# A change to a kernel

A Trainium2 kernel in raw Bass. Each change is traced through the code before it is run; then its result is given, and at the end why.

## The inputs

From the reference program:

~~~python
kernel_name = 'mk_metaformer_d4_conv_nchw256_r4_2789e0'
~~~

The reference program's inputs, by name, type and shape:

~~~text
x: float32 [4, 64, 16, 16]
L0_conv_W: float32 [64, 64]
L0_conv_b: float32 [64]
L0_ffn_Wr: float32 [64, 8]
L0_ffn_br: float32 [8]
L0_ffn_W1: float32 [8, 64, 128]
L0_ffn_b1: float32 [8, 128]
L0_ffn_W2: float32 [8, 128, 64]
L0_ffn_b2: float32 [8, 64]
L0_ffn_gamma: float32 [64]
L0_ffn_beta: float32 [64]
L1_conv_w1: float32 [64, 64, 1, 1]
L1_conv_b1: float32 [64]
L1_conv_w3: float32 [64, 64, 3, 3]
L1_conv_b3: float32 [64]
L1_conv_w5: float32 [64, 64, 5, 5]
L1_conv_b5: float32 [64]
L1_conv_wq: float32 [32, 64, 1, 1]
L1_conv_bq: float32 [32]
L1_conv_wk: float32 [32, 64, 1, 1]
L1_conv_bk: float32 [32]
L1_conv_wv: float32 [64, 64, 1, 1]
L1_conv_bv: float32 [64]
L1_conv_sigma: float32 []
L1_conv_ca_w1: float32 [4, 64, 1, 1]
L1_conv_ca_w2: float32 [64, 4, 1, 1]
L1_conv_sa_w: float32 [1, 2, 7, 7]
L1_conv_tail_w: float32 [64, 128, 1, 1]
L1_conv_tail_b: float32 [64]
L1_ffn_Wg: float32 [64, 8]
L1_ffn_bg: float32 [8]
L1_ffn_W1: float32 [8, 64, 256]
L1_ffn_b1: float32 [8, 256]
L1_ffn_W2: float32 [8, 256, 64]
L1_ffn_b2: float32 [8, 64]
L2_conv_conv_w: float32 [64, 256]
L2_conv_gamma: float32 [64]
L2_conv_beta: float32 [64]
L2_ffn_gate_w: float32 [64, 8]
L2_ffn_gate_b: float32 [8]
L2_ffn_W1: float32 [8, 64, 128]
L2_ffn_b1: float32 [8, 128]
L2_ffn_W2: float32 [8, 128, 64]
L2_ffn_b2: float32 [8, 64]
L3_conv_Wk: float32 [64, 64]
L3_conv_bk: float32 [64]
L3_conv_Wq: float32 [64, 64]
L3_conv_bq: float32 [64]
L3_conv_Wv: float32 [64, 64]
L3_conv_bv: float32 [64]
L3_conv_Wr: float32 [64, 64]
L3_conv_br: float32 [64]
L3_conv_w_dw: float32 [64, 2]
L3_ffn_gate_w: float32 [64, 8]
L3_ffn_gate_b: float32 [8]
L3_ffn_W1: float32 [8, 64, 128]
L3_ffn_b1: float32 [8, 128]
L3_ffn_W2: float32 [8, 128, 64]
L3_ffn_b2: float32 [8, 64]
~~~

## The kernel

This version passes the check below. Parts that the changes do not touch are left out, as marked.

~~~python
import math
import numpy as np
import concourse.bass as bass
from concourse import mybir
from contextlib import ExitStack
BATCH, CH, SIDE = 4, 64, 16
PIX = SIDE * SIDE
HALVES, INNER = 2, BATCH // 2
PART = HALVES * CH
COLS = INNER * PIX
TILES = COLS // 128
EXPERTS, TOP_K = 8, 2
HIDDEN = [128, 256, 128, 128]
# ... lines 14 to 16 left out
LN_EPS = [1e-6, 1e-5, 1e-5, 1e-6, 1e-5, 1e-6, 1e-5, 1e-6, 1e-5]
# ... lines 18 to 33 left out
        at, spans[pack] = 0, {}
# ... lines 35 to 39 left out
def metaformer(nc, a):
    F32, F16, BF16 = mybir.dt.float32, mybir.dt.float16, mybir.dt.bfloat16
    ALU, ACT, AX = mybir.AluOpType, mybir.ActivationFunctionType, mybir.AxisListType.X
    mm, tr = nc.tensor.matmul, nc.tensor.transpose
    act = nc.scalar.activation
    V, G = nc.vector, nc.gpsimd
    SPANS, WIDTHS = pack_plan()
    with ExitStack() as ctx:
        def sb(name, shape, dt=F32):
            return ctx.enter_context(nc.sbuf_tensor(name, shape, dt))
        def sem(name):
            return ctx.enter_context(nc.semaphore(name))
        both = [ctx.enter_context(nc.psum_tensor(f"banks{2 * i}{2 * i + 1}", [128, 1024], F32)) for i in range(2)]
        bank = [both[i // 2][:, (i % 2) * 512:(i % 2 + 1) * 512] for i in range(4)]
# ... lines 54 to 56 left out
        stage = [sb(f"w1_stage{l}", [128, EXPERTS * HIDDEN[l]]) for l in range(4)]
        w1_hi = [sb(f"w1_hi{l}", [128, EXPERTS * HIDDEN[l]], F16) for l in range(4)]
        w1_lo = [sb(f"w1_lo{l}", [128, EXPERTS * HIDDEN[l]], F16) for l in range(4)]
# ... lines 60 to 74 left out
        normed = 3 * [sb(f"normed{k}", [PART, COLS]) for k in range(3)]
        x = [x_in] + (3 * [sb(f"x{k}", [PART, COLS]) for k in range(3)])[:8]
        split_x = [sb(f"split_x{h}", [128, COLS], F16) for h in range(HALVES)]
        padded = [sb(f"padded{h}", [128, INNER * PAD_SIDE * PAD_SIDE], F16) for h in range(HALVES)]
        hidden = [sb(f"hidden{i}", [128, 2 * COLS]) for i in range(3)]
        idle_work = sb("idle_work", [128, 512], BF16)
        last_wide = sb("last_wide", [PART, COLS])
        rest = sb("rest", [PART, COLS])
        term = [sb(f"term{i}", [PART, COLS]) for i in range(3)]
        total = sb("total", [PART, COLS])
        def P(p, name):
            o, w = SPANS[p][name]
            return pack[p][:, o:o + w]
        def chunk(t, j):
            return t[:, j * PIX:(j + 1) * PIX]
        def tile(t, i):
            return t[:, i * 128:(i + 1) * 128]
        names = """act_chain ao_ps att_exp att_in att_ps attn bn_ab bn_out bn_ps bn_rstd bn_stats bn_var
            borders_zero c_tok ca_cl ca_e ca_h ca_in ca_r ca_s ca_top cbam_done conv_done conv_loaded
            conv_out conv_split corner_w ctx_ps ctx_sb dist dve_chain e_key e_lev field_bias final_ps
            first_loaded gated_c gauss_loaded idle_work_zero k_ps l0_exp l0_exp_in l0_loaded l0_mixed
            l0_part l0_q l0_relu l0_rn l0_rs2 l0_sim l0_simsq l0_t l0_t_rows l0_term l0_weight l0_x1b l0_xn
            l1_loaded l2_loaded l3_loaded lap_ps lap_sb last_wide ln_centered ln_out ln_rstd ln_squared
            ln_variance mix_ps mix_w moe_gelu moe_half moe_hidden moe_term moe_total moe_wide moe_y
            moe_y_first moe_y_sb neg_scale nonlocal_in out_stored pool_chain pool_setup q_exp q_in q_inv
            q_max q_ps q_sb qc_ps qc_sb qk_done qk_lin qk_sb qk_sq route_exp route_logits route_logits0
            route_parts route_rows route_shift route_transposed sa_bc sa_cl sa_in sa_map sa_ps small_loaded
            split_hi0 split_hi1 split_lo tail toeplitz_loaded tok_a tok_d tok_ps usum_ready v3_ps v3_rows
            v_hi v_lo v_rows v_rows_ps vtok vtok_ps w0_ps w1_loaded0 w1_loaded1 w1_loaded2 w1_loaded3
            w1_split0 w1_split1 w1_split2 w1_split3 w2_loaded0 w2_loaded1 w2_loaded2 w2_loaded3 x_loaded
            x_ready z_ps""".split()
        S = {n: sem(n) for n in names}
        block = ctx.enter_context(nc.Block())
        @block.sync
        def _(sp):
            sp.dma_start(x_in[:, :], a["x"]).then_inc(S["x_loaded"], 16)
            sp.dma_start(pack["l0"][:, :], a["pack_l0"]).then_inc(S["l0_loaded"], 16)
            sp.dma_start(stage[0][:, :], a["w1_0"]).then_inc(S["w1_loaded0"], 16)
# ... lines 113 to 116 left out
            sp.dma_start(stage[1][:, :], a["w1_1"]).then_inc(S["w1_loaded1"], 16)
# ... lines 118 to 121 left out
            for l in (2, 3):
                sp.dma_start(stage[l][:, :], a[f"w1_{l}"]).then_inc(S[f"w1_loaded{l}"], 16)
                sp.dma_start(w2[l][:, :], a[f"w2_{l}"]).then_inc(S[f"w2_loaded{l}"], 16)
# ... lines 125 to 135 left out
        usum_wide = sb("usum_wide", [128, INNER * 128])
        l0 = {n: sb(f"l0_{n}", [128, 32]) for n in "logit shifted prob scaled shifted2 prob2 shifted3 exp3 picked".split()}
# ... lines 138 to 185 left out
        NE = EXPERTS
# ... lines 187 to 196 left out
        class Steps:
            def __init__(self, eng, name):
                self.eng, self.sem, self.n = eng, S[name], 0
            def mark(self, ins):
                ins.then_inc(self.sem, 1)
                self.n += 1
                return self.n
            def link(self, ins):
                self.mark(ins)
                self.eng.wait_ge(self.sem, self.n)
        def x_count(k, j):
            return 2 * (k - 1) + j + 1
        fc_of = [h // 128 for h in HIDDEN]
# ... lines 210 to 215 stand in the diff
        conv_ps, qk_ps, gate_ps = (bank[0], bank[2]), (bank[1], bank[6]), (bank[3], bank[2])
        tail_ps = (bank[3], bank[7])
        last_y = (bank[4 + (NE - 1) % 2], bank[0])
        @block.tensor
        def _(pe):
            def busy(n, out):
                cols = out.shape[-1]
                for _ in range(n):
                    mm(out, idle_work[:, 0:128], idle_work[:, 0:cols], start=True, stop=True)
# ... lines 225 to 228 left out
            def average(k, j):
                pe.wait_ge(S["ln_squared"], 2 * k + j + 1)
                mm(bank[6 + j][:, 0:PIX], P("first", "average"), chunk(squares, j), start=True, stop=True)\
                    .then_inc(S["ln_variance"], 1)
            def averages(k):
                for j in range(INNER):
                    average(k, j)
                busy(NORM_TAIL[k], bank[0][:, :])
# ... lines 237 to 240 left out
            def x_ready(k):
# ... lines 242 to 258 stand in the diff
                    if e == 0:
                        pe.wait_ge(S["route_rows"], l)
                    if e >= 2:
                        pe.wait_ge(S["moe_term"], (NE - 1) * (l - 1) + e - 1)
                    mm(bank[6 + e % 2][:, :], select[0:48, e * 128:(e + 1) * 128], rows[0:48, :],
                       start=True, stop=True).then_inc(S["moe_wide"], 1)
                def wides(u, after_down):
                    for e in range(NE if l else 0):
                        if wide_at(e) == u and (fc > 1 or e == NE - 1) == after_down:
                            wide(e)
                def down(v):
                    e, f = divmod(v, fc)
                    pe.wait_ge(S["moe_gelu"], base + v + 1)
                    if f == 0 and e >= 2:
                        pe.wait_ge(S["moe_y_sb"], (NE - 1) * l + e - 1)
                    by_chunk = l and e == NE - 1
                    for n, cut in enumerate((slice(0, PIX), slice(PIX, 2 * PIX)) if by_chunk else (slice(0, 512),)):
                        out = last_y[n] if by_chunk else bank[4 + e % 2]
                        for h in range(HALVES):
                            last = mm(out[64 * h:64 * h + 64, cut], w2[l][:, (f * NE + e) * CH:(f * NE + e + 1) * CH],
                                      hidden[v % 3][:, h * 512 + cut.start:h * 512 + cut.stop],
                                      start=f == 0, stop=f == fc - 1)
# ... lines 281 to 301 stand in the diff
                    wides(u, True)
                    if l and u == TRANSPOSE_AT + (fc > 1):
# ... lines 304 to 308 left out
                down(units - 1)
                busy(5 if l == 1 else 8, bank[2][:, :])
# ... lines 311 to 314 left out
            for j in range(INNER):
# ... lines 316 to 322 left out
                if j == 0:
                    pe.wait_ge(S["l0_loaded"], 16)
                    pe.wait_ge(S["ln_out"], 2)
                    for i in range(TILES):
                        last = mm(tile(bank[4], i), tile(normed[0], i), P("l0", "W"), start=True, stop=True)
                    last.then_inc(S["l0_t"], 1)
            pe.wait_ge(S["l0_t_rows"], 1)
            for j in range(INNER):
                pe.wait_ge(S["l0_simsq"], 2 * j + 2)
                for m in range(2):
                    for h in range(HALVES):
                        at = (2 * j + m) * 128 + 64 * h
                        last = mm(bank[5 + j][64 * h:64 * h + 64, 0:PIX], t_rows[:, at:at + 64],
                                  sq_sim[:, (2 * j + h) * 512 + m * PIX:(2 * j + h) * 512 + (m + 1) * PIX],
# ... lines 337 to 347 stand in the diff
                center(3, j, x[2], x_ready(2))
                average(3, j)
            busy(NORM_TAIL[3], bank[0][:, :])
            image = lambda ap: ap.rearrange("p (y x) -> p y x", x=SIDE)
            def queries_keys(j):
                pe.wait_ge(S["l1_loaded"], 16)
                pe.wait_ge(S["conv_out"], j + 1)
                for h in range(HALVES):
                    last = mm(qk_ps[j][64 * h:64 * h + 64, 0:PIX], P("l1", f"qk{h}"), chunk(O, j), start=True, stop=True)
# ... lines 357 to 362 left out
            def channel_gates(j):
                pe.wait_ge(S["small_loaded"], 64)
                pe.wait_ge(S["ca_r"], j + 1)
                mm(gate_ps[j][:, 0:1], ca2[0:8, :], ca_in[:, j:j + 1], start=True, stop=True).then_inc(S["ca_s"], 1)
# ... lines 367 to 387 left out
                    last = tr(tile(gate_ps[j], m), tile(gated, 2 * j + m), P("l0", "identity"))
# ... lines 389 to 471 left out
            for j in range(INNER):
                pe.wait_ge(S["ln_out"], 2 * 5 + j + 1)
# ... lines 474 to 479 left out
            mm(bank[0][:, :], P("l2", "w0"), normed[5][:, :], start=True, stop=True).then_inc(S["w0_ps"], 1)
            busy(12, bank[3][:, :])
            pe.wait_ge(S["bn_stats"], 1)
            mm(bank[4][:, 0:2], P("l2", "pair_mean"), bn[:, 6:8], start=True, stop=True).then_inc(S["bn_ps"], 1)
# ... lines 484 to 490 left out
            pe.wait_ge(S["ln_out"], 16)
            for i in range(TILES):
                last = tr(tile(bank[3], i), tile(U, i), P("l0", "identity"))
            last.then_inc(S["vtok_ps"], 1)
            mm(bank[0][:, :], P("l3", "wk"), U[:, :], start=True, stop=True).then_inc(S["k_ps"], 1)
# ... lines 496 to 506 left out
                    last = tr(tile(bank[b], i), tile(src, i), P("l0", "identity"))
# ... lines 508 to 531 left out
            for j in range(INNER):
# ... lines 533 to 539 left out
                if j == 0:
# ... lines 541 to 544 left out
                    last.then_inc(S["mix_ps"], 1)
            pe.wait_ge(S["q_sb"], 1)
            for i in range(TILES):
                last = tr(tile(bank[1], i), tile(qtok[3], i), P("l0", "identity"))
# ... lines 549 to 551 left out
            for j in range(INNER):
                pe.wait_ge(S["mix_w"], 2 * j + 2)
# ... lines 554 to 558 left out
        def _(sc):
            sc.dma_start(pack["first"][:, :], a["pack_first"]).then_inc(S["first_loaded"], 16)
            nc.scalar.preload_act_table_set("natural_log_exp_and_others")
            st = Steps(sc, "act_chain")
            def square(k, j):
                sc.wait_ge(S["ln_centered"], 2 * k + j + 1)
                act(chunk(squares, j), bank[4 + j][:, 0:PIX], ACT.Square).then_inc(S["ln_squared"], 1)
            def inverse_deviation(k, j):
                sc.wait_ge(S["ln_variance"], 2 * k + j + 1)
                st.link(act(chunk(log_var, j), bank[6 + j][:, 0:PIX], ACT.Ln,
                            bias=P("first", "eps6" if LN_EPS[k] == 1e-6 else "eps5")))
                act(chunk(rstd, j), chunk(log_var, j), ACT.Exp, scale=-0.5).then_inc(S["ln_rstd"], 1)
            def norm(k):
                for j in range(INNER):
# ... lines 573 to 606 stand in the diff
                        e = u // fc - 1
                        sc.wait_ge(S["moe_y"], base + u)
                        act(y_sb[e], bank[4 + e % 2][:, :], ACT.Identity, bias=P(f"l{l}", "e_b2")[:, e:e + 1])\
                            .then_inc(S["moe_y_sb"], 1)
                if l:
                    sc.wait_ge(S["moe_wide"], NE * l)
                    act(last_wide[:, :], bank[7][:, :], ACT.Copy).then_inc(S["last_wide"], 1)
# ... lines 614 to 620 stand in the diff
            sc.wait_ge(S["first_loaded"], 16)
            for j in range(INNER):
                square(0, j)
            for j in range(INNER):
                inverse_deviation(0, j)
                act(chunk(rs2, j), chunk(log_var, j), ACT.Exp, scale=-1.0).then_inc(S["l0_rs2"], 1)
                sc.wait_ge(S["l0_q"], j + 1)
                st.link(act(chunk(lognorm, j), chunk(qnorm, j), ACT.Ln, scale=float(CH)))
                act(chunk(rnorm, j), chunk(lognorm, j), ACT.Exp, scale=-0.5).then_inc(S["l0_rn"], 1)
            for i in range(BATCH):
# ... lines 631 to 640 stand in the diff
            experts(0, image_routing)
            norm(2)
# ... lines 643 to 645 left out
            for j in range(INNER):
                if j:
                    inverse_deviation(3, 1)
                sc.wait_ge(S["ln_out"], 2 * 3 + j + 1)
                for h in range(HALVES):
                    act(pads[h][64 * h:64 * h + 64, j, 2:2 + SIDE, 2:2 + SIDE],
                        grid(chunk(normed[3], j)[64 * h:64 * h + 64, :]), ACT.Copy).then_inc(S["v_hi"], 1)
            sc.wait_ge(S["pool_setup"], SETUP)
            def similarities(j):
                sc.wait_ge(S["neg_scale"], 1)
                marks = []
                for i in (2 * j, 2 * j + 1):
                    sc.wait_ge(S["dist"], i + 1)
                    cut = slice(i * 512, (i + 1) * 512)
                    marks.append(st.mark(act(simil[:, cut], bank[4 + i][:, :], ACT.Exp, scale=neg_scale[:, 0:1])))
                for i in (2 * j, 2 * j + 1):
                    cut = slice(i * 512, (i + 1) * 512)
                    sc.wait_ge(st.sem, marks[i - 2 * j])
                    act(attn[:, cut], simil[:, cut], ACT.Exp, bias=P("first", "minus_one")).then_inc(S["attn"], 1)
            def gate_pixels(j):
                part = [sa[:, (4 * j + n) * PIX:(4 * j + n + 1) * PIX] for n in range(4)]
                sc.wait_ge(S["sa_cl"], j + 1)
# ... lines 668 to 670 left out
            for j in range(INNER):
                sc.wait_ge(S["conv_done"], j + 1)
                act(chunk(O, j), conv_ps[j][:, 0:PIX], ACT.Identity, bias=conv_b[:, 0:1],
                    accum_out=stats[:, 2 * j:2 * j + 1]).then_inc(S["conv_out"], 1)
                sc.wait_ge(S["qk_done"], j + 1)
                act(chunk(QK, j), qk_ps[j][:, 0:PIX], ACT.Identity, bias=P("l1", "qk_b")).then_inc(S["qk_sb"], 1)
                sc.wait_ge(S["qk_sb"], j + 1)
                for h in range(HALVES):
# ... lines 679 to 682 left out
                    if h == 0:
                        sc.wait_ge(S["ca_cl"], j + 1)
                        act(ca[:, 4 * j + 1:4 * j + 2], ca[:, 4 * j:4 * j + 1], ACT.Exp, scale=-1.0)\
                            .then_inc(S["ca_e"], 1)
# ... lines 687 to 693 stand in the diff
            st.link(act(bn[:, 12:13], bn[:, 11:12], ACT.Ln, bias=P("first", "eps5")))
            act(bn[:, 13:14], bn[:, 12:13], ACT.Exp, scale=-0.5).then_inc(S["bn_rstd"], 1)
            sc.wait_ge(S["bn_ab"], 2)
# ... lines 697 to 703 stand in the diff
            act(tok["v"][:, :], bank[3][:, :], ACT.Copy).then_inc(S["vtok"], 1)
            for j in range(INNER):
                sc.wait_ge(S["field_bias"], 2)
                act(chunk(ekey, j), chunk(bank[0], j), ACT.Exp, bias=fbias[:, j:j + 1], accum_out=Z[:, j:j + 1])\
                    .then_inc(S["e_key"], 1)
            for j in range(INNER):
                act(chunk(elev[0], j), chunk(normed[7], j), ACT.Exp, bias=fbias[:, 2 + 3 * j:3 + 3 * j],
                    accum_out=Z[:, 2 + 3 * j:3 + 3 * j]).then_inc(S["e_lev"], 1)
            for j in range(INNER):
                sc.wait_ge(S["field_bias"], 3 + j)
# ... lines 714 to 717 left out
            for n, (b, name) in enumerate(((0, "ek"), (6, "e0"), (3, "e1"), (4, "e2"))):
                sc.wait_ge(S["tok_ps"], (1, 2, 5, 6)[n])
                act(tok[name][:, :], bank[b][:, :], ACT.Copy).then_inc(S["tok_a"], 1)
            sc.wait_ge(S["q_in"], 1)
            act(qtok[2][:, :], qtok[1][:, :], ACT.Exp).then_inc(S["q_exp"], 1)
            for j in range(INNER):
                sc.wait_ge(S["att_in"], j + 1)
                for v in range(3):
                    c = 3 * j + v
                    act(att_exp[:, c * 64:(c + 1) * 64], bank[6 + j][:, v * 64:(v + 1) * 64], ACT.Exp,
                        scale=iZ[:, 2 + c:3 + c], bias=att_bias[:, c:c + 1], accum_out=att_z[:, c:c + 1])\
                        .then_inc(S["att_exp"], 1)
# ... lines 730 to 736 stand in the diff
            st = Steps(ve, "dve_chain")
            TT, TS, STT = V.tensor_tensor, V.tensor_scalar, V.scalar_tensor_tensor
# ... lines 739 to 742 left out
            def norm_chunk(k, j):
                ve.wait_ge(S["ln_rstd"], 2 * k + j + 1)
                TT(chunk(normed[k], j), bank[4 + j][:, 0:PIX], chunk(rstd, j), ALU.mult).then_inc(S["ln_out"], 1)
# ... lines 746 to 758 stand in the diff
                st.link(TT(g8(c("eq")), g8(values), spread_to(peak, 8), ALU.is_equal))
                st.link(TT(c("r"), c("eq"), rank[:, 0:n], ALU.mult))
                st.link(rmax(s("at"), g8(c("r"))))
                st.link(TT(g8(out), g8(c("r")), spread_to(s("at"), 8), ALU.is_equal))
            def without_first(values, n):
                st.link(STT(rt["rest"][:, 0:n], rt["oh1"][:, 0:n], -3e38, values, ALU.mult, ALU.add))
                st.link(rmax(rs_["peak2"][:, 0:n // 8], g8(rt["rest"][:, 0:n])))
            def exp_of(t, n):
# ... lines 767 to 779 stand in the diff
                without_first(rt["logit"][:, :], 64)
                t, less, inverse = (rt[name][:, :] for name in ("exp", "less", "inverse"))
                ve.wait_ge(S["route_exp"], l)
                st.mark(TS(less, t, -1.0, 1.0, ALU.mult, ALU.add))
                st.link(TT(g8(rt["eq"][:, :]), g8(rest), spread_to(rs_["peak2"][:, :], 8), ALU.is_equal))
                st.mark(V.reciprocal(inverse, less))
                st.link(TT(rt["r"][:, :], rt["eq"][:, :], rank[:, :], ALU.mult))
                st.mark(STT(t, t, 1.0, inverse, ALU.add, ALU.mult))
                st.link(rmax(rs_["at"][:, :], g8(rt["r"][:, :])))
                if l > 1:
                    st.mark(rsum(rs_["sum"][:, :], g8(t)))
                st.link(TT(g8(oh2), g8(rt["r"][:, :]), spread_to(rs_["at"][:, :], 8), ALU.is_equal))
                if l > 1:
                    st.mark(V.reciprocal(rs_["inv"][:, :], rs_["sum"][:, :]))
                st.link(TT(rt["mask"][:, :], oh1, oh2, ALU.add))
                st.link(TT(rt["picked"][:, :], rt["mask"][:, :], rt["exp"][:, :], ALU.mult))
                if l == 1:
                    st.link(rsum(rs_["sum"][:, :], g8(rt["picked"][:, :])))
                    st.link(V.reciprocal(rs_["inv"][:, :], rs_["sum"][:, :]))
                st.link(TT(g8(rt["weight"][:, :]), g8(rt["picked"][:, :]), spread_to(rs_["inv"][:, :], 8), ALU.mult))
                part = [parts[:, :].rearrange("p (g a e) -> p g a e", a=3, e=8)[:, :, n, :] for n in range(3)]
                st.link(V.tensor_copy(part[0], g8(rt["weight"][:, :])))
                st.link(TT(g8(rt["rem"][:, :]), g8(rt["weight"][:, :]), part[0], ALU.subtract))
                st.link(V.tensor_copy(part[1], g8(rt["rem"][:, :])))
                TT(part[2], g8(rt["rem"][:, :]), part[1], ALU.subtract).then_inc(S["route_parts"], 1)
                ve.wait_ge(S["route_transposed"], l)
                V.tensor_copy(rows[:, :], bank[7][0:48, :].bitcast(BF16)[:, 0:COLS]).then_inc(S["route_rows"], 1)
# ... lines 807 to 821 stand in the diff
                for j in range(INNER):
                    if j == 0:
                        ve.wait_ge(S["moe_y_first"], l)
                    else:
                        ve.wait_ge(S["moe_y"], base)
                    st.link(STT(chunk(term[1], j), chunk(last_y[j], j), P(f"l{l}", "e_b2")[:, NE - 1:NE],
                                chunk(last_wide, j), ALU.add, ALU.mult))
                    TT(chunk(x[2 * l + 2], j), chunk(term[1], j), chunk(rest, j), ALU.add).then_inc(S["x_ready"], 1)
            V.memset(idle_work[:, :], 0.0).then_inc(S["idle_work_zero"], 1)
            ve.wait_ge(S["w1_loaded0"], 16)
            V.tensor_copy(w1_hi[0][:, :], stage[0][:, :]).then_inc(S["w1_split0"], 1)
            ve.wait_ge(S["w1_split0"], 1)
            TT(w1_lo[0][:, :], stage[0][:, :], w1_hi[0][:, :], ALU.subtract).then_inc(S["w1_split0"], 1)
            for j in range(INNER):
# ... lines 836 to 840 left out
                ve.wait_ge(S["ln_out"], j + 1)
                TT(chunk(unit, j), chunk(normed[0], j), chunk(rnorm, j), ALU.mult).then_inc(S["l0_xn"], 1)
            ve.wait_ge(S["l0_loaded"], 16)
            ve.wait_ge(S["l0_t"], 1)
            TT(t_rows[:, :].rearrange("p (g c) -> p g c", c=64), bank[4][:, :].rearrange("p (g c) -> p g c", c=64),
               repeat(P("l0", "b_row"), 8), ALU.add).then_inc(S["l0_t_rows"], 1)
            for i in range(BATCH):
                ve.wait_ge(S["l0_relu"], i + 1)
                cut = slice(i * 512, (i + 1) * 512)
                TT(sq_sim[:, cut], relu_sim[:, cut], relu_sim[:, cut], ALU.mult).then_inc(S["l0_simsq"], 1)
# ... lines 851 to 853 left out
            for j in range(INNER):
                ve.wait_ge(S["ln_rstd"], 2 * 1 + j + 1)
                STT(chunk(normed[1], j), bank[4 + j][:, 0:PIX], 1.0, chunk(rstd, j), ALU.mult, ALU.mult,
                    accum_out=usum[:, j:j + 1]).then_inc(S["ln_out"], 1)
# ... lines 858 to 864 stand in the diff
            st.link(STT(c4("logit"), g8(bank[7][:, 0:32]), 1.0 / PIX, repeat(P("l0", "router_b"), 4), ALU.mult, ALU.add))
            st.link(rmax(s4("peak"), c4("logit")))
            TT(c4("shifted"), c4("logit"), spread_to(s4("peak"), 8), ALU.subtract).then_inc(S["l0_exp_in"], 1)
            ve.wait_ge(S["l0_exp"], 1)
            exp_of(l0["prob"][:, :], 32)
# ... lines 870 to 872 left out
            st.link(rsum(l0_small["load"][:, :], l0["prob"][:, :].rearrange("p (g e) -> p e g", e=8)))
# ... lines 874 to 879 left out
            TT(c4("shifted2"), c4("scaled"), spread_to(s4("peak2"), 8), ALU.subtract).then_inc(S["l0_exp_in"], 1)
# ... lines 881 to 886 left out
            TT(c4("shifted3"), c4("prob2"), spread_to(s4("peak3"), 8), ALU.subtract).then_inc(S["l0_exp_in"], 1)
# ... lines 888 to 910 left out
            for e in range(L0_SHARE, NE):
                if e < NE - 1:
                    ve.wait_ge(S["moe_y_sb"], e + 1)
                else:
                    ve.wait_ge(S["moe_y"], NE)
                y = y_sb[e] if e < NE - 1 else bank[4 + e % 2]
                for j in range(INNER):
                    w = l0_weight[:, j * 8 + e:j * 8 + e + 1]
                    if e == L0_SHARE:
                        st.mark(TT(l0_b2s[:, j:j + 1], l0_weight[:, j * 8 + NE - 1:j * 8 + NE],
                                   P("l0", "e_b2")[:, NE - 1:NE], ALU.mult))
                        TS(chunk(total, j), chunk(y, j), w, None, ALU.mult).then_inc(S["l0_term"], 1)
# ... lines 923 to 926 left out
            ve.wait_ge(st.sem, st.n)
            ve.wait_ge(S["l0_part"], 3 * L0_SHARE)
            for j in range(INNER):
                ve.wait_ge(S["l0_term"], 2 * (NE - L0_SHARE) + j - 1)
# ... lines 931 to 933 left out
            for j in range(INNER):
                norm_chunk(2, j)
                ve.wait_ge(S["ln_out"], 2 * 2 + j + 1)
# ... lines 937 to 939 left out
            for j in range(INNER):
                norm_chunk(3, j)
                for h in range(HALVES):
                    ve.wait_ge(S["v_hi"], 2 * j + h + 1)
                    here, other = slice(64 * h, 64 * h + 64), slice(64 - 64 * h, 128 - 64 * h)
                    win = lambda rows_: pads[h][rows_, j, 2:2 + SIDE, 2:2 + SIDE]
                    TT(win(other), grid(chunk(normed[3], j)[here, :]), win(here), ALU.subtract).then_inc(S["v_lo"], 1)
# ... lines 947 to 976 left out
            def token_features(j):
# ... lines 978 to 981 left out
                ve.wait_ge(st.sem, summed)
# ... lines 983 to 1014 left out
            normalise(1)
# ... lines 1016 to 1023 stand in the diff
            hp = hpad[:, :].rearrange("p (b y x) -> p b y x", b=2, y=10)
            def scaled(j):
                ve.wait_ge(S["z_ps"], j + 1)
                return st.mark(TS(zp[:, j, :, 1:9], bank[1 + j][:, 0:64].rearrange("p (y x) -> p y x", x=8), 1.0 / 32,
                                  None, ALU.mult))
            def side_edges(j, after):
                ve.wait_ge(st.sem, after)
                st.mark(V.tensor_copy(zp[:, j, :, 0:1], zp[:, j, :, 1:2]))
                return st.mark(V.tensor_copy(zp[:, j, :, 9:10], zp[:, j, :, 8:9]))
            def widened(j, after):
                ve.wait_ge(st.sem, after)
                st.mark(STT(hp[:, j, 1:9, 0::2], zp[:, j, :, 1:9], 3.0, zp[:, j, :, 0:8], ALU.mult, ALU.add))
                return st.mark(STT(hp[:, j, 1:9, 1::2], zp[:, j, :, 1:9], 3.0, zp[:, j, :, 2:10], ALU.mult, ALU.add))
            def top_edges(j, after):
                ve.wait_ge(st.sem, after)
                st.mark(V.tensor_copy(hp[:, j, 0, :], hp[:, j, 1, :]))
                return st.mark(V.tensor_copy(hp[:, j, 9, :], hp[:, j, 8, :]))
            def heightened(j, after):
                ve.wait_ge(st.sem, after)
# ... lines 1043 to 1045 left out
            def with_w0(j, after):
                ve.wait_ge(st.sem, after)
                return st.mark(TT(chunk(bn_in, j), chunk(bank[0], j), chunk(upsampled, j), ALU.add))
            def statistics(j, after):
                ve.wait_ge(st.sem, after)
# ... lines 1051 to 1066 left out
            ve.wait_ge(st.sem, at[1])
# ... lines 1068 to 1079 left out
            st.link(TS(chunk(bn_relu, 0), chunk(bn_in, 0), bn[:, 14:15], bn[:, 16:17], ALU.mult, ALU.add))
            STT(chunk(x[5], 0), chunk(bn_relu, 0), 0.0, chunk(x[4], 0), ALU.max, ALU.add).then_inc(S["x_ready"], 1)
# ... lines 1082 to 1089 stand in the diff
            pk = lambda c: peak[:, c:c + 3 * (INNER - 1) + 1:3]
            ve.wait_ge(S["ln_out"], 16)
            st.link(rmax(pk(2), pairs(normed[7][:, :])))
# ... lines 1093 to 1099 left out
            for j in range(INNER):
# ... lines 1101 to 1105 left out
                ve.wait_ge(st.sem, st.n)
# ... lines 1107 to 1113 left out
            ve.wait_ge(st.sem, q_added)
# ... lines 1115 to 1129 left out
            for j in range(INNER):
# ... lines 1131 to 1135 left out
                if j == 0:
                    ve.wait_ge(S["mix_ps"], 1)
# ... lines 1138 to 1140 left out
            for j in range(INNER):
# ... lines 1142 to 1151 left out
                for h in range(HALVES):
                    r = slice(64 * h, 64 * h + 64)
                    STT(mix_bd[r, j * 128 + 64 * h:j * 128 + 64 * h + 64], e[r, :], inv[r, :], mine[r, :],
                        ALU.mult, ALU.add).then_inc(S["mix_w"], 1)
            for j in range(INNER):
                ve.wait_ge(S["final_ps"], j + 1)
# ... lines 1158 to 1165 stand in the diff
            po.dma_start(pack["l1"][:, :], a["pack_l1"]).then_inc(S["l1_loaded"], 16)
            po.dma_start(select[:, :], a["select"]).then_inc(S["small_loaded"], 16)
# ... lines 1168 to 1171 left out
            for h in range(HALVES):
                G.memset(padded[h][:, :], 0.0).then_inc(S["borders_zero"], 1)
# ... lines 1174 to 1181 left out
            G.tensor_tensor(sig2[:, :], P("l1", "cb1"), P("l1", "cb3"), ALU.add).then_inc(S["pool_chain"], 1)
# ... lines 1183 to 1191 left out
            G.tensor_tensor(taps[:, 2, 2, :], taps[:, 2, 2, :], conv1[:, :], ALU.add).then_inc(S["pool_chain"], 1)
            po.wait_ge(S["pool_chain"], 5)
            G.tensor_copy(conv_hi[:, :], conv5[:, :]).then_inc(S["conv_split"], 1)
            po.wait_ge(S["conv_split"], 1)
            G.tensor_tensor(conv_lo[:, :], conv5[:, :], conv_hi[:, :], ALU.subtract).then_inc(S["conv_split"], 1)
            po.wait_ge(S["l0_loaded"], 16)
            po.wait_ge(S["x_ready"], 2)
            G.tensor_scalar(x1_beta[:, :], x[1][:, :], P("l0", "beta"), None, ALU.add).then_inc(S["l0_x1b"], 1)
            def split_weights(l):
                po.wait_ge(S[f"w1_loaded{l}"], 16)
                G.tensor_copy(w1_hi[l][:, :], stage[l][:, :]).then_inc(S[f"w1_split{l}"], 1)
                po.wait_ge(S[f"w1_split{l}"], 1)
                G.tensor_tensor(w1_lo[l][:, :], stage[l][:, :], w1_hi[l][:, :], ALU.subtract)\
                    .then_inc(S[f"w1_split{l}"], 1)
            split_weights(1)
            po.wait_ge(S["l0_weight"], 2)
            po.wait_ge(S["ln_out"], 4)
# ... lines 1209 to 1221 left out
            G.tensor_tensor(part[0], w[0], w[1], ALU.add).then_inc(S["corner_w"], 1)
            G.tensor_tensor(part[1], w[0], w[1], ALU.subtract).then_inc(S["corner_w"], 1)
            G.tensor_tensor(part[2], w[1], w[0], ALU.subtract).then_inc(S["corner_w"], 1)
            po.wait_ge(S["corner_w"], 3)
            G.tensor_tensor(corner[0], part[0], w[2], ALU.add).then_inc(S["corner_w"], 1)
            G.tensor_tensor(corner[1], part[1], w[2], ALU.subtract).then_inc(S["corner_w"], 1)
            G.tensor_tensor(corner[2], part[2], w[2], ALU.subtract).then_inc(S["corner_w"], 1)
            G.tensor_tensor(corner[3], w[2], part[0], ALU.subtract).then_inc(S["corner_w"], 1)
# ... lines 1230 to 1232 left out
            G.tensor_tensor(bias_out[:, :], P("l3", "br"), P("l3", "dw0"), ALU.mult).then_inc(S["pool_setup"], 1)
            G.tensor_tensor(wr_scaled[:, :], P("l3", "wr"), P("l3", "dw0_row"), ALU.mult).then_inc(S["pool_setup"], 1)
# ... lines 1235 to 1242 stand in the diff
                    if e:
                        po.wait_ge(S["moe_total"], before + e)
                    po.wait_ge(S["moe_term"], (NE - 1) * (l - 1) + e + 1)
                    G.tensor_tensor(total[:, :], (total if e else x[2 * l + 1])[:, :], term[e % 3][:, :], ALU.add)\
                        .then_inc(S["moe_total"], 1)
            split(4, 1)
            accumulate(1)
            split(6, 2)
# ... lines 1251 to 1273 left out
def _gauss_levels():
# ... lines 1275 to 1292 left out
    both = np.concatenate([m.T for m in maps], axis=1).astype(np.float32)
# ... lines 1294 to 1360 left out
    at = np.arange(SIDE)[:, None] - np.arange(SIDE)[None, :] + 15
# ... lines 1362 to 1374 left out
~~~

## The check

Each version is built for the chip and then run in the instruction-level simulator with its race detector on. The run must end, and the outputs must be finite and agree with the reference within bounds. A version can fail by a data race, a semaphore race, a deadlock, NaN or inf, wrong values, a read of memory that it has not written, or a refusal by the build. The simulator fills memory that was never written with NaN and refuses most reads of bytes that still belong to an earlier tile.

## Change 1, to the kernel above

~~~diff
--- before.py
+++ after.py
@@ -210,6 +210,7 @@
         unit_base = [sum(NE * fc_of[i] for i in range(l)) for l in range(4)]
         LN_FFN = [1, 4, 6, 8]
         TRANSPOSE_AT = 3
+        STRAIGHT = 2
         L0_SHARE = 1
         SUM_ON_POOL = 5
         NORM_TAIL = [8, 7, 2, 4, 7, 4, 7, 7, 7]
@@ -242,17 +243,47 @@
                 return lambda j: pe.wait_ge(S["x_ready"], x_count(k, j))
             def experts(l, k):
                 fc, base = fc_of[l], unit_base[l]
-                if l:
-                    pe.wait_ge(S["ln_out"], 2 * k + 2)
+                units = NE * fc
+                def router():
+                    if l == 0:
+                        pe.wait_ge(S["usum_ready"], 2)
+                        for j in range(INNER):
+                            last = mm(bank[7][:, 16 * j:16 * j + 16], usum_wide[:, j * 128:(j + 1) * 128],
+                                      P("l0", "router"), start=True, stop=True)
+                        last.then_inc(S["route_logits0"], 1)
+                        return
                     pe.wait_ge(S[f"l{l}_loaded"], 16)
                     for i in range(TILES):
                         last = mm(bank[7][:, i * 16:(i + 1) * 16], tile(normed[k], i), P(f"l{l}", "router"),
                                   start=True, stop=True)
                     last.then_inc(S["route_logits"], 1)
-                busy(1, bank[0][:, :])
-                pe.wait_ge(S[f"w1_split{l}"], 2)
-                pe.wait_ge(S[f"w2_loaded{l}"], 16)
-                units = NE * fc
+                def up_straight(u):
+                    e, f = divmod(u, fc)
+                    at = e * HIDDEN[l] + f * 128
+                    for j in range(INNER):
+                        if u == 0:
+                            pe.wait_ge(S["ln_out"], 2 * k + j + 1)
+                        for h in range(HALVES):
+                            r, cut = slice(64 * h, 64 * h + 64), h * 512 + j * PIX
+                            last = mm(both[u % 2][:, cut:cut + PIX], stage[l][r, at:at + 128], chunk(normed[k], j)[r, :],
+                                      start=True, stop=True)
+                        if u == 0 and j == 0:
+                            last.then_inc(S["moe_half"], 1)
+                    last.then_inc(S["moe_hidden"], 1)
+                def up_split(u):
+                    e, f = divmod(u, fc)
+                    at = e * HIDDEN[l] + f * 128
+                    pe.wait_ge(S["moe_gelu"], base + u - 1)
+                    if u == STRAIGHT:
+                        pe.wait_ge(S[f"w1_split{l}"], 2)
+                        pe.wait_ge(S["split_lo"], 4 * l + 4)
+                        pe.wait_ge(S["split_hi0"], 2 * l + 2)
+                        pe.wait_ge(S["split_hi1"], 2 * l + 2)
+                    for h in range(HALVES):
+                        out = both[u % 2][:, h * 512:(h + 1) * 512]
+                        mm(out, w1_hi[l][:, at:at + 128], split_x[h][:, :], start=True, stop=False)
+                        last = mm(out, w1_lo[l][:, at:at + 128], split_x[h][:, :], start=False, stop=True)
+                    last.then_inc(S["moe_hidden"], 1)
                 def wide_at(e):
                     return max(TRANSPOSE_AT + (fc > 1) + 1 + e // 2, fc * (e - 1) + 1)
                 def wide(e):
@@ -281,21 +312,13 @@
                         if by_chunk and n == 0 and f == fc - 1:
                             last.then_inc(S["moe_y_first"], 1)
                     last.then_inc(S["moe_y"], 1)
+                pe.wait_ge(S[f"w1_loaded{l}"], 16)
                 for u in range(units):
-                    e, f = divmod(u, fc)
-                    if u >= 2:
-                        pe.wait_ge(S["moe_gelu"], base + u - 1)
-                    at = e * HIDDEN[l] + f * 128
-                    for h in range(HALVES):
-                        out = both[u % 2][:, h * 512:(h + 1) * 512]
-                        if u == 0:
-                            pe.wait_ge(S["split_lo"], 4 * l + 2 * h + 2)
-                            pe.wait_ge(S[f"split_hi{h}"], 2 * l + 2)
-                        mm(out, w1_hi[l][:, at:at + 128], split_x[h][:, :], start=True, stop=False)
-                        last = mm(out, w1_lo[l][:, at:at + 128], split_x[h][:, :], start=False, stop=True)
-                        if l and h == 0 and u == 0:
-                            last.then_inc(S["moe_half"], 1)
-                    last.then_inc(S["moe_hidden"], 1)
+                    (up_straight if u < STRAIGHT else up_split)(u)
+                    if u == (0 if l else 1):
+                        router()
+                    if u == 1:
+                        pe.wait_ge(S[f"w2_loaded{l}"], 16)
                     wides(u, False)
                     if u:
                         down(u - 1)
@@ -337,11 +360,6 @@
                                   start=m == 0, stop=m == 1)
                 last.then_inc(S["l0_mixed"], 1)
             norm(1, x[1], x_ready(1))
-            pe.wait_ge(S["usum_ready"], 2)
-            for j in range(INNER):
-                last = mm(bank[7][:, 16 * j:16 * j + 16], usum_wide[:, j * 128:(j + 1) * 128], P("l0", "router"),
-                          start=True, stop=True)
-            last.then_inc(S["route_logits0"], 1)
             experts(0, 1)
             norm(2, total, lambda j: pe.wait_ge(S["l0_term"], 2 * (NE - L0_SHARE) + j + 1))
             for j in range(INNER):
@@ -573,34 +591,33 @@
                     square(k, j)
                 for j in range(INNER):
                     inverse_deviation(k, j)
-            def split(k, l):
-                for h in range(1 if l else HALVES):
-                    for j in range(INNER):
-                        if h == 0:
-                            sc.wait_ge(S["ln_out"], 2 * k + j + 1)
-                        act(chunk(split_x[h], j)[64 * h:64 * h + 64, :], chunk(normed[k], j)[64 * h:64 * h + 64, :],
-                            ACT.Copy).then_inc(S[f"split_hi{h}"], 1)
-                nc.scalar.preload_act_table_set("gelu_and_others")
+            def split_images():
+                for j in range(INNER):
+                    for h in range(HALVES):
+                        r = slice(64 * h, 64 * h + 64)
+                        act(chunk(split_x[h], j)[r, :], chunk(normed[1], j)[r, :], ACT.Copy)\
+                            .then_inc(S[f"split_hi{h}"], 1)
             def tanh_half(out, in_):
                 return act(out, in_, ACT.Tanh, scale=0.5)
             def experts(l, between):
                 fc, base = fc_of[l], unit_base[l]
-                if l == 0:
-                    between(-1)
+                nc.scalar.preload_act_table_set("gelu_and_others")
                 for u in range(NE * fc):
                     e, f = divmod(u, fc)
                     if u >= 3:
                         sc.wait_ge(S["moe_y"], base + u - 2)
-                    by_halves = l and u == 0
-                    for cut in (slice(0, 512), slice(512, 1024)) if by_halves else (slice(0, 1024),):
-                        if by_halves and cut.start == 0:
-                            sc.wait_ge(S["moe_half"], l)
-                        else:
-                            sc.wait_ge(S["moe_hidden"], base + u + 1)
-                        last = act(hidden[u % 3][:, cut], both[u % 2][:, cut], ACT.Gelu,
-                                   bias=P(f"l{l}", "e_b1")[:, e * fc + f:e * fc + f + 1])
-                        if by_halves and cut.start == 0:
-                            between(-1)
+                    bias = P(f"l{l}", "e_b1")[:, e * fc + f:e * fc + f + 1]
+                    if u == 0:
+                        by_image = lambda t, j: t[:, :].rearrange("p (h n) -> p h n", h=2)[:, :, j * PIX:(j + 1) * PIX]
+                        for j in range(INNER):
+                            if j == 0:
+                                sc.wait_ge(S["moe_half"], l + 1)
+                            else:
+                                sc.wait_ge(S["moe_hidden"], base + 1)
+                            last = act(by_image(hidden[0], j), by_image(both[0], j), ACT.Gelu, bias=bias)
+                    else:
+                        sc.wait_ge(S["moe_hidden"], base + u + 1)
+                        last = act(hidden[u % 3][:, :], both[u % 2][:, :], ACT.Gelu, bias=bias)
                     last.then_inc(S["moe_gelu"], 1)
                     between(u)
                     if u and u % fc == 0:
@@ -614,7 +631,7 @@
                 nc.scalar.preload_act_table_set("natural_log_exp_and_others")
             def route_exp(l):
                 def step(u):
-                    if u < 0:
+                    if u == 0:
                         sc.wait_ge(S["route_shift"], l)
                         tanh_half(rt["exp"][:, :], rt["shifted"][:, :]).then_inc(S["route_exp"], 1)
                 return step
@@ -631,10 +648,11 @@
                 sc.wait_ge(S["l0_sim"], i + 1)
                 act(relu_sim[:, i * 512:(i + 1) * 512], bank[i][:, :], ACT.Relu).then_inc(S["l0_relu"], 1)
             norm(1)
-            split(1, 0)
             def image_routing(u):
-                if u in (-1, 2, 3):
-                    n = (-1, 2, 3).index(u)
+                if u == 0:
+                    split_images()
+                if u in (1, 4, 5):
+                    n = (1, 4, 5).index(u)
                     sc.wait_ge(S["l0_exp_in"], n + 1)
                     a_in, a_out = (("shifted", "prob"), ("shifted2", "prob2"), ("shifted3", "exp3"))[n]
                     tanh_half(l0[a_out][:, :], l0[a_in][:, :]).then_inc(S["l0_exp"], 1)
@@ -687,7 +705,6 @@
                 similarities(j)
                 gate_pixels(j)
             norm(4)
-            split(4, 1)
             experts(1, route_exp(1))
             norm(5)
             sc.wait_ge(S["bn_var"], 1)
@@ -697,7 +714,6 @@
             act(chunk(bn_relu, 1), chunk(bn_in, 1), ACT.Relu, bias=bn[:, 16:17], scale=bn[:, 14:15])\
                 .then_inc(S["bn_out"], 1)
             norm(6)
-            split(6, 2)
             experts(2, route_exp(2))
             norm(7)
             sc.wait_ge(S["vtok_ps"], 1)
@@ -730,7 +746,6 @@
             sc.wait_ge(S["qc_ps"], 1)
             act(query[:, :], bank[1][:, :], ACT.Copy).then_inc(S["qc_sb"], 1)
             norm(8)
-            split(8, 3)
             experts(3, route_exp(3))
         @block.vector
         def _(ve):
@@ -746,13 +761,12 @@
             def norm(k):
                 for j in range(INNER):
                     norm_chunk(k, j)
-            def split(k, l):
+            def split_low(k, l, j):
                 for h in range(HALVES):
-                    for j in range(INNER):
-                        ve.wait_ge(S[f"split_hi{h}"], 2 * l + j + 1)
-                        here, other = slice(64 * h, 64 * h + 64), slice(64 - 64 * h, 128 - 64 * h)
-                        TT(chunk(split_x[h], j)[other, :], chunk(normed[k], j)[here, :], chunk(split_x[h], j)[here, :],
-                           ALU.subtract).then_inc(S["split_lo"], 1)
+                    ve.wait_ge(S[f"split_hi{h}"], 2 * l + j + 1)
+                    here, other = slice(64 * h, 64 * h + 64), slice(64 - 64 * h, 128 - 64 * h)
+                    TT(chunk(split_x[h], j)[other, :], chunk(normed[k], j)[here, :], chunk(split_x[h], j)[here, :],
+                       ALU.subtract).then_inc(S["split_lo"], 1)
             def first_of(values, peak, n, rank, out):
                 c = lambda name: rt[name][:, 0:n]
                 s = lambda name: rs_[name][:, 0:n // 8]
@@ -767,13 +781,15 @@
                 st.link(TS(rt["less"][:, 0:n], t, -1.0, 1.0, ALU.mult, ALU.add))
                 st.link(V.reciprocal(rt["inverse"][:, 0:n], rt["less"][:, 0:n]))
                 st.link(STT(t, t, 1.0, rt["inverse"][:, 0:n], ALU.add, ALU.mult))
-            def route(l):
+            def route(k, l):
                 p = f"l{l}"
+                split_low(k, l, 0)
                 ve.wait_ge(S["route_logits"], l)
                 st.link(TT(g8(rt["logit"][:, :]), g8(bank[7][:, 0:64]), repeat(P(p, "router_b"), 8), ALU.add))
                 st.link(rmax(rs_["peak"][:, :], g8(rt["logit"][:, :])))
                 TT(g8(rt["shifted"][:, :]), g8(rt["logit"][:, :]), spread_to(rs_["peak"][:, :], 8), ALU.subtract)\
                     .then_inc(S["route_shift"], 1)
+                split_low(k, l, 1)
                 ve.wait_ge(S["route_shift"], l)
                 rank, oh1, oh2, rest = P("l0", "rank"), rt["oh1"][:, :], rt["oh2"][:, :], rt["rest"][:, :]
                 first_of(rt["logit"][:, :], rs_["peak"][:, :], 64, rank, oh1)
@@ -807,15 +823,17 @@
             def experts(l):
                 base, k, terms = unit_base[l] + NE * fc_of[l], NE * (l - 1), (NE - 1) * l
                 for e in range(NE - 1):
+                    if e == NE - 2:
+                        ve.wait_ge(S["moe_total"], SUM_ON_POOL * l)
+                        ve.wait_ge(S["moe_term"], terms - 1)
+                        st.mark(TT(rest[:, :], rest[:, :], total[:, :], ALU.add))
                     ve.wait_ge(S["moe_wide"], k + e + 1)
                     ve.wait_ge(S["moe_y_sb"], (NE - 1) * l + e + 1)
                     if e >= 3 and e != SUM_ON_POOL:
                         ve.wait_ge(S["moe_total"], SUM_ON_POOL * (l - 1) + e - 2)
                     out = rest if e == SUM_ON_POOL else term[e % 3]
                     TT(out[:, :], y_sb[e], bank[6 + e % 2][:, :], ALU.mult).then_inc(S["moe_term"], 1)
-                ve.wait_ge(S["moe_total"], SUM_ON_POOL * l)
-                ve.wait_ge(S["moe_term"], terms - 1)
-                st.link(TT(rest[:, :], rest[:, :], total[:, :], ALU.add))
+                ve.wait_ge(st.sem, st.n)
                 ve.wait_ge(S["moe_term"], terms)
                 st.mark(TT(rest[:, :], rest[:, :], term[(NE - 2) % 3][:, :], ALU.add))
                 ve.wait_ge(S["last_wide"], l)
@@ -858,7 +876,8 @@
                 ve.wait_ge(S["ln_out"], 2 * 1 + j + 1)
                 V.tensor_copy(usum_wide[:, j * 128:(j + 1) * 128], usum[:, j:j + 1].broadcast_to([128, 128]))\
                     .then_inc(S["usum_ready"], 1)
-            split(1, 0)
+            for j in range(INNER):
+                split_low(1, 0, j)
             ve.wait_ge(S["route_logits0"], 1)
             s4 = lambda name: l0_small[name][:, 0:4]
             c4 = lambda name: g8(l0[name][:, :])
@@ -1016,8 +1035,7 @@
             gate_both(1)
             add_input(1)
             norm(4)
-            split(4, 1)
-            route(1)
+            route(4, 1)
             experts(1)
             norm(5)
             zp = zpad[:, :].rearrange("p (b y x) -> p b y x", b=2, x=10)
@@ -1082,8 +1100,7 @@
             ve.wait_ge(S["bn_out"], 1)
             TT(chunk(x[5], 1), chunk(bn_relu, 1), chunk(x[4], 1), ALU.add).then_inc(S["x_ready"], 1)
             norm(6)
-            split(6, 2)
-            route(2)
+            route(6, 2)
             experts(2)
             norm(7)
             pairs = lambda t: t.rearrange("p (b n) -> p b n", b=INNER)
@@ -1158,8 +1175,7 @@
                 STT(chunk(x[7], j), bank[1 + j][:, 0:PIX], bias_out[:, 0:1], chunk(x[6], j), ALU.add, ALU.add)\
                     .then_inc(S["x_ready"], 1)
             norm(8)
-            split(8, 3)
-            route(3)
+            route(8, 3)
             experts(3)
         @block.gpsimd
         def _(po):
@@ -1235,8 +1251,10 @@
             def split(k, l):
                 for j in range(INNER):
                     po.wait_ge(S["ln_out"], 2 * k + j + 1)
-                    G.tensor_copy(chunk(split_x[1], j)[64:128, :], chunk(normed[k], j)[64:128, :])\
-                        .then_inc(S["split_hi1"], 1)
+                    for h in range(HALVES):
+                        r = slice(64 * h, 64 * h + 64)
+                        G.tensor_copy(chunk(split_x[h], j)[r, :], chunk(normed[k], j)[r, :])\
+                            .then_inc(S[f"split_hi{h}"], 1)
             def accumulate(l):
                 before = SUM_ON_POOL * (l - 1)
                 for e in range(SUM_ON_POOL):
~~~

### Trace

1. Hunks in order.
 - Constants: `STRAIGHT = 2`.
 - Tensor `experts`: `router()` is moved inside. `up_straight` (u = 0, 1) multiplies fp32 `stage[l]` by `normed[k]`, and `up_split` (u >= 2) uses fp16. The PSUM is `both[u % 2]`, banks 0,1 or 2,3; `moe_half` now also counts layer 0.
 - Tensor unit loop: waits `w1_loaded`, calls the router after u = 0 (after u = 1 for layer 0), waits `w2_loaded` at u = 1.
 - The layer 0 router block before `experts(0, 1)` goes away.
 - Scalar: `split` becomes `split_images` (layer 0 only); Gelu of unit 0 is cut by image j through `by_image`; `route_exp` steps at u = 0; image routing steps at 1, 4, 5; the `split(k, l)` calls go.
 - Vector: `split_low(k, l, j)` is called inside `route`; the `rest + total` add moves to e = 6.
 - Pool: `split` writes both halves and increments `split_hi0` and `split_hi1`.

2. Operands of `up_straight`. `stage[l][r, at:at + 128]` and `chunk(normed[k], j)[r, :]` both start at partition 64h and span 64 partitions; output is `[128, 256]` fp32. Does row half 1 of the weights hold the same matrix as half 0? The fp16 form multiplies all 128 rows of `w1_hi` by a `split_x[h]` holding high parts in one half and low parts in the other, so the weight halves must be equal. For j=0,h=0 the columns are 0:256 (bank 0); j=0,h=1 gives 512:768 (bank 1); j=1 gives 256:512 (bank 0) and 768:1024 (bank 1). Each output is within one bank. Row tile 0-63 writes only bank h=0, and row tile 64-127 only bank h=1, so the row-tile hazard does not arise here. `start=True, stop=True` makes each a whole group; clearing bank bits at j=1 keeps the j=0 data.

3. `stage` readiness: `pe.wait_ge(S[f"w1_loaded{l}"], 16)` stands before the unit loop. `normed` readiness: `ln_out` at 2k+1 for j=0 and 2k+2 for j=1. Both close.

4. WAR on `both[0]` and `both[1]` at u = 0, 1, with no `moe_gelu` wait. Earlier readers of these banks in the previous expert layer are Gelu, whose results feed `down`, then `x_ready`, the norm, and `ln_out`. At layer 0 the reader of banks 0-3 is the Relu of `l0_sim`, upstream of `x_ready` through `l0_mixed`. At u = 2 `pe.wait_ge(S["moe_gelu"], base + u - 1)` asks base+1, the Gelu of unit 0 on the same banks. The reuse closes.

5. Gelu of unit 0. The tensor side increments after the j=0 pair: `if u == 0 and j == 0: last.then_inc(S["moe_half"], 1)`. It then goes to j=1 with only `pe.wait_ge(S["ln_out"], 2 * k + j + 1)` and writes bank 0 columns 256:512 and bank 1 columns 256:512. The scalar side does `sc.wait_ge(S["moe_half"], l + 1)` and reads `by_image(both[0], 0)`, which is `[128, 2, 256]`: columns 0:256 and 512:768, thus banks 0 and 1, all four quadrants. Counts: layer 0 waits 1, layer 3 waits 4, one increment a layer; they agree.
 Question: does anything order that read against the j=1 matmuls? The scalar queue signals nothing before `last.then_inc(S["moe_gelu"], 1)` after the j=1 part. The tensor queue's next look at `moe_gelu` is at u = 1 in `down(0)` or at u = 2. `ln_out` for j=1 comes from the vector engine and owes nothing to this Gelu. So the read is unordered with the writes.

6. Are the bytes disjoint, and does that save it? The columns are disjoint. The Trainium skill (PSUM) states that a TensorE write and a ScalarE read in one bank and quadrant at the same time raise a collision, even at disjoint columns, and that PSUM must be guarded by bank. In the removed form the first cut was `slice(0, 512)`, bank 0 only, while the tensor engine wrote bank 1 for h=1; that separation by bank is lost. The last expert's `by_chunk` still uses separate banks, `last_y`, for the same reason.
 Overlap in time: j=1 matmuls are fp32 over 256 columns, two of them, and Gelu over 512 elements follows the `moe_half` increment. With both `ln_out` counts reached, the matmuls come straight after the increment. At layers 1-3 j=1 of the norm may come a little later, still inside or near the Gelu. No schedule constraint excludes the overlap.

7. Remaining places. Layer 0 `split_images` runs at `between(0)`, after `moe_hidden` base+1, which follows `ln_out` 4; `split_hi` gets 2 per half. Pool gives 2 per half per later layer, so 2l+2 agrees; `split_lo` gets 4 a layer, and 4l+4 agrees.

8. Cycle check, layer 1: the vector engine does `split_low(…, 0)`, which needs only Pool, then `route_logits`, which the tensor engine sends after u = 0. Then `route_shift` goes to the scalar engine and `split_low(…, 1)` follows; the tensor engine's `split_lo` wait at u = 2 is met. Layer 0: `split_low` needs `split_images` after Gelu 0, then `route_logits0` after u = 1, which needs `usum_ready`, issued earlier on the vector queue. Scalar u = 1 waits `l0_exp_in` 1 afterwards. No cycle.

9. Vector add at e = 6: `moe_term` reaches 7(l-1)+6 = 7l-1 = terms - 1 by then, and `moe_total` 5l needs terms 0 to 4 only. `rest` was written at e = 5. `ve.wait_ge(st.sem, st.n)` precedes the next use of `rest`. This closes.

10. Router bank 7: its previous reader is the Ln of chunk 1, upstream of `ln_out` 2k+2, which u = 0 has waited on. The bias `e_b1` at layers 1-3 lies in packs already used by earlier phases, such as `P("l1", "qk_b")`, `P("l2", "w0")`, `P("l3", "wk")`. This closes.

11. Weighing. The counts and dataflow are coherent, so wrong values, deadlock and uninitialised reads are unlikely. The standing fault is in step 5: ScalarE reads banks 0 and 1 for image 0 while TensorE writes the same banks for image 1, unordered, first at layer 0. The forecast is a PSUM bank conflict, with the remaining doubt being whether the detector tests whole banks or only bytes.

Verdict before the run: it fails with a data race (chance of passing: 17 in 100).

### Result

The version failed with a data race.

~~~text
PsumBankConflict: PSUM bank conflict (core 0): Activation READ(banks01) and the earlier PE WRITE(banks01) both use PSUM bank 0, partitions 0-31, and nothing orders them: the earlier instruction is PE instruction #57 and engine Activation is only synchronized with PE instructions through #56.
Prior Instruction I-152 :  PE Matmult wait:S[ln_out]>=4 out=[dt.float32@banks01_set+256:[[1024, 128], [1, 256]]] in=[dt.float32@normed1_set+256:[[512, 64], [1, 256]], dt.float32@w1_stage0_set:[[1024, 64], [1, 128]]] start_tensor_calc=True stop_tensor_calc=True tile_size=(64, 128) tile_position=(0, 0) 
Current Instruction I-1227 : ACT Activation wait:S[moe_half]>=1 out=[dt.float32@hidden0_set:[[1024, 128], [512, 2], [1, 256]]] in=[dt.float32@banks01_set:[[1024, 128], [512, 2], [1, 256]], dt.float32@pack_l0_set+344:[[426, 128], [1, 1]], 1, 0] func=ActivationFunctionType.Gelu 
~~~

## Trying a fix

Steps 5 and 6 found this: the Activation reads bank 0 after `moe_half` 1, knowing PE only through #56, while PE #57 writes image 1 at `banks01_set+256`. A count returned after image 0's Gelu must hold image 1's matmuls, keeping Gelu by image.

~~~diff
--- before.py
+++ after.py
@@ -103,5 +103,5 @@
             v_hi v_lo v_rows v_rows_ps vtok vtok_ps w0_ps w1_loaded0 w1_loaded1 w1_loaded2 w1_loaded3
             w1_split0 w1_split1 w1_split2 w1_split3 w2_loaded0 w2_loaded1 w2_loaded2 w2_loaded3 x_loaded
-            x_ready z_ps""".split()
+            x_ready z_ps moe_half_read""".split()
         S = {n: sem(n) for n in names}
         block = ctx.enter_context(nc.Block())
@@ -264,4 +264,6 @@
                         if u == 0:
                             pe.wait_ge(S["ln_out"], 2 * k + j + 1)
+                            if j:
+                                pe.wait_ge(S["moe_half_read"], l + 1)
                         for h in range(HALVES):
                             r, cut = slice(64 * h, 64 * h + 64), h * 512 + j * PIX
@@ -616,4 +618,6 @@
                                 sc.wait_ge(S["moe_hidden"], base + 1)
                             last = act(by_image(hidden[0], j), by_image(both[0], j), ACT.Gelu, bias=bias)
+                            if j == 0:
+                                last.then_inc(S["moe_half_read"], 1)
                     else:
                         sc.wait_ge(S["moe_hidden"], base + u + 1)
~~~

Each layer gives `moe_half_read` one increment, so `l + 1` matches at layers 0 to 3, and banks 0 and 1 are released before image 1 is written. Image 0's Gelu waits only for `moe_half`, so the new wait closes no cycle. One more semaphore is needed, which should fit. The remaining doubt is a fault in later layers or in a left-out line that the first stop hid. Chance of passing: 82 in 100.

The patched version passed the check.

The run confirms that `moe_half_read` orders image 0's Gelu before image 1's writes, in the simulator and not on a chip. The patch cures the fault. It gives up the overlap of unit 0's image 1 matmuls with image 0's Gelu; the straight fp32 products and Gelu by image stay. No other printed place shows the same slip. The new wait was tested only together with its increment.

## Why change 1 failed

The deciding rule is the PSUM page of the Trainium skill: TensorE and ScalarE must be kept apart by bank and 32-partition quadrant, not by address. Before the change, layers 1 to 3 kept it by cutting unit 0 by h, bank 0 for Gelu and bank 1 for the matmuls still to come; layer 0 ran one Gelu after `moe_hidden`. By the same page the fault could also show on a chip, as `PSUM_COLLISION` with mostly wrong data read.

The trace in hindsight. The forecast was right. Steps 5 and 6 decided it, and the result settles the closing doubt, since the detector tests bank and partitions rather than bytes.

Step 4 is false in "Earlier readers of these banks in the previous expert layer are Gelu". At layers 1 to 3 `last_y` also places the last expert's image 1 in `bank[0]`, and the vector engine reads it with the `STT` on `chunk(last_y[j], j)`. That read comes before the `x_ready` increment, so it does not upset the conclusion. Step 4 also passes over reads of banks 0 to 3 between two expert layers, such as the one of `bank[0]` in `with_w0`; their ordering rests partly on left-out lines, and the passing run reports no fault there. Step 10 holds at every layer: at layer 0 the Ln of `inverse_deviation(1, 1)` reads bank 7, and u = 0 waits `ln_out` 4.

Step 4's layer 0 ordering and step 8's Pool order rest partly on left-out lines.

To carry over. When a consumer is started on part of a PSUM tile while TensorE still writes the rest, check that the parts lie in different banks or quadrants, or that a wait orders the two; disjoint columns of one bank are not enough.
